# Chained single-head, dual, multi-head and linear attention with a feed-forward block

A Trainium2 kernel in raw Bass, and a series of changes to it. Each change is traced through the code, then its result is given.

The kernel takes two batches of a 128-channel 16x16 image through single-head attention, position and channel attention, eight-head attention, a convolutional linear attention and a feed-forward block. Each engine runs its own fixed list of stages, mostly `(stage, batch)` pairs, with a software-pipelined head loop of `STEPS + LAG` = 19 steps in the middle. Matmul results land in eight PSUM banks that the stages reuse, under names such as `LA` to `LD` in the late part, and the scalar and vector engines move them to SBUF. All ordering between engines comes from counted semaphores: an engine's instruction adds one per result, a DMA adds 16, and a consumer waits for a count that depends on batch, head or tap. The vector engine also orders its own dependent instructions through the running count `vec`.

## The inputs

The reference program's inputs, by name, type and shape:

~~~text
x: float32 [2, 128, 16, 16]
L0_conv_gamma: float32 [128]
L0_conv_beta: float32 [128]
L0_conv_wq: float32 [128, 128]
L0_conv_bq: float32 [128]
L0_conv_wk: float32 [128, 128]
L0_conv_bk: float32 [128]
L0_conv_wv: float32 [128, 128]
L0_conv_bv: float32 [128]
L0_conv_wp: float32 [128, 128]
L0_conv_bp: float32 [128]
L1_conv_Wq: float32 [16, 128]
L1_conv_bq: float32 [16]
L1_conv_Wk: float32 [16, 128]
L1_conv_bk: float32 [16]
L1_conv_Wv: float32 [128, 128]
L1_conv_bv: float32 [128]
L1_conv_gamma_pam: float32 [1]
L1_conv_gamma_cam: float32 [1]
L2_conv_Wq: float32 [192, 128]
L2_conv_Wk: float32 [192, 128]
L2_conv_Wv: float32 [128, 128]
L2_conv_Wout: float32 [128, 128]
L2_conv_bout: float32 [128]
L3_conv_norm_g: float32 [128, 1, 1]
L3_conv_q_w: float32 [128, 128]
L3_conv_q_dw: float32 [128, 1, 3, 3]
L3_conv_k_w: float32 [128, 128]
L3_conv_k_dw: float32 [128, 1, 3, 3]
L3_conv_v_w: float32 [128, 128]
L3_conv_v_dw: float32 [128, 1, 3, 3]
L3_conv_out_w: float32 [128, 128]
L3_conv_out_norm_g: float32 [128, 1, 1]
L3_conv_ff_g1: float32 [128, 1, 1]
L3_conv_ff_w1: float32 [256, 128]
L3_conv_ff_g2: float32 [256, 1, 1]
L3_conv_ff_w2: float32 [128, 256]
~~~

## The kernel

This version passes the check below. Parts that the changes do not touch are left out, as marked.

~~~python
import concourse.bass as bass
from concourse import mybir
from contextlib import ExitStack
NB = 2
C = 128
H = W = 16
N = H * W
NT = N // 128
CQ = C // 8
HEADS, D = 8, 16
QUAD = 32
HG = C // QUAD
NG = HEADS // HG
EMB = 64
HID = 2 * C
TAPS = 9
PARTS = 3
PAIRS = C // D
GN_GROUP = 4
EPS_GN, EPS_LN = 1e-6, 1e-5
PACK_A = [("gmean", C),
          ("gamma", 1), ("beta", 1), ("bq0", 1), ("bk0", 1), ("bv0", 1), ("bp0", 1),
# ... lines 23 to 25 left out
FIRST_A = PACK_A[:-5]
PACK_B = [("wqkT1", 2 * QUAD), ("wvT1", C),
          ("wqx", C), ("wkx", C), ("wqe", C), ("wke", C), ("emb", N), ("headcol", HEADS),
          ("wv2", C), ("wout", C)]
PACK_C = [("w1x1T", 3 * C), ("cmean", C), ("headmask", C), ("outwT", C), ("w1T", HID), ("w2T", HID), ("kdw", TAPS), ("vdw", TAPS)]
# ... lines 31 to 36 left out
def build(nc, x, pack_a, pack_b, pack_c, taps, out):
    fp32 = mybir.dt.float32
    ALU = mybir.AluOpType
    ACT = mybir.ActivationFunctionType
    AX = mybir.AxisListType
    with ExitStack() as ctx:
        def sb(name, shape):
            return ctx.enter_context(nc.sbuf_tensor(name, shape, fp32))
        def sb16(name, shape):
            return ctx.enter_context(nc.sbuf_tensor(name, shape, mybir.dt.bfloat16))
        def sem(name):
            return ctx.enter_context(nc.semaphore(name))
# ... lines 49 to 52 left out
        def A(name):
            return wa[:, at_a[name][0]:at_a[name][1]]
        def B(name):
            return wb[:, at_b[name][0]:at_b[name][1]]
        def K(name):
            return wc[:, at_c[name][0]:at_c[name][1]]
# ... lines 59 to 74 left out
        def per_batch(name, shape):
            return [sb(f"{name}_{b}", shape) for b in range(NB)]
# ... lines 77 to 104 left out
        stacks_dram = [nc.dram_tensor(f"stacks_{n}", (HEADS, D, PAIRS, N), mybir.dt.bfloat16, kind="Internal").ap() for n in "qk"]
# ... lines 106 to 110 left out
        LAG = 3
# ... lines 112 to 134 left out
        bank = [ctx.enter_context(nc.psum_tensor(f"bank{i}", [128, 512], fp32)) for i in range(8)]
        def tiles(t, n=NT):
            return t[:, :].rearrange("p (t c) -> p t c", t=n)
        LA, LB, LC, LD = (bank[6], bank[4]), (bank[3], bank[7]), (bank[2], bank[0]), (bank[5], bank[1])
        STEPS = NB * HEADS
# ... lines 140 to 143 left out
        CENTRE_FIRST = [(0, 0), (0, -1)] + [(dy, dx) for dy in (-1, 0, 1) for dx in (-1, 0, 1) if (dy, dx) not in ((0, 0), (0, -1))]
        def tap(name, dy, dx):
            return K(name)[:, 3 * (dy + 1) + dx + 1:3 * (dy + 1) + dx + 2]
        def shifted(dy, dx):
            return ((slice(max(0, -dy), H - max(0, dy)), slice(max(0, -dx), W - max(0, dx))),
                    (slice(max(0, dy), H + min(0, dy)), slice(max(0, dx), W + min(0, dx))))
        NAMES = """a2_in warm_set vec a_in x_in b_in c_in tap_in zeroed mhalf_set wg_done conv_w wpv_p wpv_w bias0_w gbv_w outw_c w1g_w w1c_w
# ... lines 151 to 191 left out
            def inverse_root(dst, src, ready, done, b, width):
                pool.wait_ge(ready, b + 1)
                nc.gpsimd.tensor_tensor(dst, src, mhalf[:, 0:width], ALU.pow).then_inc(done, 1)
# ... lines 195 to 215 left out
            def root(n, ready, done):
                return lambda b: inverse_root(rs3[b][:, n, :], ve3[b][:, n, :], ready, done, b, NT)
# ... lines 218 to 220 left out
                def stage(b):
                    for n in range(first, last):
                        (oy, ox), (iy, ix) = shifted(*CENTRE_FIRST[n])
                        pool.wait_ge(s["vprod_d"], TAPS * b + n + 1)
                        if n > 1:
                            pool.wait_ge(s["vsum_d"], (TAPS - 1) * b + n - 1)
                        nc.gpsimd.tensor_add(vacc[b][:, oy, ox], vacc[b][:, oy, ox], vprod[n - 1][:, iy, ix]).then_inc(s["vsum_d"], 1)
                return stage
            def rs2_widen(b):
                pool.wait_ge(s["rs2_d"], b + 1)
                nc.gpsimd.tensor_copy(rsx2[b][:, :, :, :], rsum2[b][:, :, :].unsqueeze(3).broadcast_to([128, NT, HEADS, D])).then_inc(s["rsx2_d"], 1)
# ... lines 232 to 235 left out
        def _(act):
# ... lines 237 to 243 left out
            def k0_evac(b):
                act.wait_ge(s["k0_p"], b + 1)
                nc.scalar.activation(k0[b][:, :], bank[4 * b + 1][:, 0:N], ACT.Identity, bias=A("bk0")).then_inc(s["k0_d"], 1)
            def v0_evac(b):
                act.wait_ge(s["v0_p"], b + 1)
                nc.scalar.activation(v0[b][:, :, :], tiles(bank[4 * b + 2], 4)[:, 0:NT, :], ACT.Copy).then_inc(s["v0_d"], 1)
            def exps0(b):
                exps(b, bank[4 * b + 3], p0, nmax[b][:, 0:NT], psum_[b][:, 0:NT], s["max0_d"], s["e0_d"])
            def p0T_evac(b):
                act.wait_ge(s["t0_p"], b + 1)
                nc.scalar.activation(pT0[b][:, :, :], tiles(bank[4 * b]), ACT.Copy).then_inc(s["pT0b_d"], 1)
            def rb0_evac(b):
                act.wait_ge(s["rb0_p"], b + 1)
                nc.scalar.activation(rb0[b][:, :], bank[4 * b + 1][:, 0:N], ACT.Copy).then_inc(s["rb0_d"], 1)
            def k1_evac(b):
                act.wait_ge(s["qk1_p"], b + 1)
                nc.scalar.activation(k1[b][:, :], bank[4 * b][QUAD:2 * QUAD, 0:N], ACT.Identity, bias=A("bk1")[0:QUAD, :]).then_inc(s["k1_d"], 1)
            def v1_evac(b):
                act.wait_ge(s["v1_p"], b + 1)
                nc.scalar.activation(v1[b][:, :, :], tiles(bank[4 * b + 3], 4)[:, 0:NT, :], ACT.Copy, scale=A("gpam")).then_inc(s["v1_d"], 1)
            def exps1(b):
                exps(b, bank[4 * b + 2], p1, nmax[b][:, NT:2 * NT], psum_[b][:, NT:2 * NT], s["max1_d"], s["e1_d"])
            def p1T_evac(b):
                act.wait_ge(s["t1_p"], b + 1)
                nc.scalar.activation(pT1[b][:, :, :], tiles(bank[4 * b]), ACT.Copy).then_inc(s["pT1b_d"], 1)
            def rb1_evac(b):
                act.wait_ge(s["rb1_p"], b + 1)
                nc.scalar.activation(rb1[b][:, :], bank[4 * b + 1][:, 0:N], ACT.Copy).then_inc(s["rb1_d"], 1)
            def pamT_evac(b):
                act.wait_ge(s["pamT_p"], b + 1)
                nc.scalar.activation(pamT[b][:, :, :], tiles(bank[4 * b], 4)[:, 0:NT, :], ACT.Copy).then_inc(s["pamT_d"], 1)
# ... lines 275 to 278 left out
            for stage, b in ((k0_evac, 0), (v0_evac, 0), (k0_evac, 1), (exps0, 0), (exps0, 1), (v0_evac, 1), (rb0_evac, 0), (p0T_evac, 1),
                             (rb0_evac, 1), (k1_evac, 0), (v1_evac, 0), (k1_evac, 1), (exps1, 0), (exps1, 1), (v1_evac, 1), (rb1_evac, 0),
                             (p1T_evac, 1), (rb1_evac, 1), (pamT_evac, 0), (pamT_evac, 1), (energy_exp, 0), (energy_exp, 1)):
                stage(b)
            def v2_evac(b):
                act.wait_ge(s["v2_p"], b + 1)
                act.wait_ge(s["v2_zeroed"], b + 1)
                heads = tiles(bank[4 * b + 2], 4)[:, 0:NT, :].rearrange("p t (i e d) -> p t i e d", i=HG, e=NG)
                padded = v2[b][:, :, :].rearrange("p t (g i e d) -> p t g i e d", g=NG, i=HG, e=NG)
                for g in range(NG):
                    nc.scalar.activation(padded[:, :, g, :, g, :], heads[:, :, :, g, :], ACT.Copy).then_inc(s["v2_d"], 1)
            def head_exps(u):
                b, h = head_of(u)
                act.wait_ge(s["max2_d"], u + 1)
                if u >= P2_RING:
                    act.wait_ge(s["t2_p"], u - P2_RING + 1)
                for t in range(NT):
                    nc.scalar.activation(p2[u % P2_RING][:, t, :], tiles(bank[u % S2_BANKS])[:, t, :], ACT.Exp,
                                         bias=nmax2[b][:, h, t:t + 1], accum_out=sum2[b][:, t, h:h + 1]).then_inc(s["e2_d"], 1)
            def head_evac(u):
                act.wait_ge(s["t2_p"], u + 1)
                if u >= PT2_RING:
                    act.wait_ge(s["pv2_p"], (u - PT2_RING) // HG + 1)
                nc.scalar.activation(pT2[u % PT2_RING][:, :, :], tiles(bank[4 + u % T2_BANKS]), ACT.Copy).then_inc(s["pT2o_d"], 1)
            def rb2_evac(b):
                act.wait_ge(s["rb2_p"], b + 1)
                nc.scalar.activation(rb2[b][:, :], LA[b][:, 0:N], ACT.Copy).then_inc(s["rb2_d"], 1)
            def rs2_widen(b):
                act.wait_ge(s["rs2_d"], b + 1)
                nc.scalar.activation(rsx2[b][:, :, :, :], rsum2[b][:, :, :].unsqueeze(3).broadcast_to([128, NT, HEADS, D]),
                                     ACT.Copy).then_inc(s["rsx2_d"], 1)
            def shift_edges(b):
                act.wait_ge(s["f_d"], b + 1)
                act.wait_ge(s["zeroed"], 3 * NB)
                nc.scalar.activation(fsh[0][b][:, 1:H + 1, 1:W], fsh[1][b][:, 1:H + 1, 0:W - 1], ACT.Copy).then_inc(s["f0_d"], 1)
                nc.scalar.activation(fsh[2][b][:, 1:H + 1, 0:W - 1], fsh[1][b][:, 1:H + 1, 1:W], ACT.Copy).then_inc(s["f2_d"], 1)
            def v_products(first, last):
                def stage(b):
                    act.wait_ge(s["v1x1_p"], b + 1)
                    act.wait_ge(s["t2_p"], STEPS)
                    for n in range(first, last):
                        if b and n:
                            act.wait_ge(s["vsum_d"], n)
                        dst = vprod[n - 1] if n else vacc[b][:, :, :]
                        nc.scalar.activation(dst, LC[b][:, 0:N].rearrange("p (h w) -> p h w", h=H), ACT.Copy,
                                             scale=tap("vdw", *CENTRE_FIRST[n])).then_inc(s["vprod_d"], 1)
                return stage
            def q_exp(b):
                act.wait_ge(s["qs_d"], b + 1)
                nc.scalar.activation(eq[b][:, :, :, :], qs[b][:, :, :, :], ACT.Exp).then_inc(s["eq_d"], 1)
            def k_exp(b):
                act.wait_ge(s["k3m_d"], b + 1)
                nc.scalar.activation(ek[b][:, :], kc[b][:, :], ACT.Exp, bias=nmk[b][:, :],
                                     accum_out=sumk[b][:, :]).then_inc(s["ek_d"], 1)
            def ekT_evac(b):
                act.wait_ge(s["ekT_p"], b + 1)
                nc.scalar.activation(ekT[b][:, :, :], tiles(LB[b], 4)[:, 0:NT, :], ACT.Copy).then_inc(s["ekT_d"], 1)
            def v3_evac(b):
                act.wait_ge(s["v3_p"], b + 1)
                nc.scalar.activation(v3[b][:, :, :], tiles(LD[b], 4)[:, 0:NT, :], ACT.Copy).then_inc(s["v3_d"], 1)
            def qT_evac(b):
                act.wait_ge(s["qT_p"], b + 1)
                nc.scalar.activation(qT[b][:, :], LB[b][:, 0:N], ACT.Copy).then_inc(s["qT_d"], 1)
            def o3_tanh(b):
                act.wait_ge(s["o3_p"], b + 1)
                nc.scalar.activation(th[b][:, :], LA[b][:, 0:N], ACT.Tanh, scale=0.5).then_inc(s["th_d"], 1)
            def yc_evac(b):
                act.wait_ge(s["yc_p"], b + 1)
                nc.scalar.activation(ycg[b][:, :], LC[b][:, 0:N], ACT.Copy, scale=A("out_norm_g")).then_inc(s["ycg_d"], 1)
            def gelu_table(b):
                act.wait_ge(s["mhalf_set"], 1)
                nc.scalar.activation(gelu_first[:, :], mhalf[:, 0:1], ACT.Gelu).then_inc(s["table_set"], 1)
# ... lines 351 to 356 left out
            def hT_evac(b):
                act.wait_ge(s["hT_p"], b + 1)
                nc.scalar.activation(hT3[b][:, :, :], tiles(LC[b]), ACT.Copy).then_inc(s["hT_d"], 1)
            def rb6_evac(b):
                act.wait_ge(s["rb6_p"], b + 1)
                nc.scalar.activation(rb4[b][:, :], LB[b][:, 0:N], ACT.Copy).then_inc(s["rb6_d"], 1)
            def first_parts(b):
                act.wait_ge(s["q2_d"], NB)
                act.wait_ge(s["k2_d"], NB)
                for n, src in enumerate((q2[1], k2[1])):
                    nc.scalar.activation(parts2[n][:, 0, :], src[:, :], ACT.Copy).then_inc(s["part_d"], 1)
            def second_parts(b):
                for n in range(2):
                    act.wait_ge(s["rest_d"], n + 1)
                    nc.scalar.activation(parts2[n][:, 1, :], rest2[n][:, :], ACT.Copy).then_inc(s["part_d"], 1)
            between = {11: rb2_evac, 17: shift_edges}
            v2_evac(0)
            first_parts(1)
            second_parts(1)
            for u in range(STEPS + LAG):
                if u >= LAG and (u - LAG) % 2:
                    head_evac(u - LAG)
                if u < STEPS:
                    head_exps(u)
                if u == 0:
                    v2_evac(1)
                if u in between:
                    between[u](0)
            for stage, b in ((rs2_widen, 1), (v_products(0, 4), 0), (rb2_evac, 1), (v_products(4, TAPS), 0), (k_exp, 0),
                             (shift_edges, 1), (q_exp, 0), (v_products(0, TAPS), 1), (ekT_evac, 0), (qT_evac, 0), (v3_evac, 0),
                             (k_exp, 1), (q_exp, 1), (ekT_evac, 1), (v3_evac, 1), (qT_evac, 1), (o3_tanh, 0),
                             (o3_tanh, 1), (gelu_table, 1), (yc_evac, 0), (yc_evac, 1), (gelu, 0), (gelu, 1), (hT_evac, 0), (hT_evac, 1), (rb6_evac, 0), (rb6_evac, 1)):
                stage(b)
        @block.vector
        def _(dve):
            counts = {}
            def vec_done(name):
                counts.setdefault(name, []).append(sum(len(c) for c in counts.values()) + 1)
            def vec_at(name, nth):
                return counts[name][nth - 1]
            def vec_last(name):
                return counts[name][-1]
            def norm_stats(b, n, src, ready, ve_d, count):
                for t in range(NT):
                    dve.wait_ge(ready, count(t))
                    nc.vector.bn_stats(st3[b][:, n, t, :], src(t)).then_inc(s["vec"], 1)
# ... lines 403 to 409 left out
            def row_max(b, scores, ready, nm, max_d):
                dve.wait_ge(ready, b + 1)
                nc.vector.tensor_reduce(nm, tiles(scores), AX.X, ALU.max, negate=True).then_inc(max_d, 1)
# ... lines 413 to 457 left out
            def max0(b):
                row_max(b, bank[4 * b + 3], s["s0_p"], nmax[b][:, 0:NT], s["max0_d"])
            def sums0(b):
                dve.wait_ge(s["e0_d"], NT * (b + 1))
                nc.vector.reciprocal(rsum0[b][:, :], psum_[b][:, 0:NT]).then_inc(s["rs0_d"], 1)
            def p0T_evac(b):
                dve.wait_ge(s["t0_p"], b + 1)
                nc.vector.tensor_copy(pT0[b][:, :, :], tiles(bank[4 * b])).then_inc(s["pT0_d"], 1)
            def centre_ff(b):
                dve.wait_ge(s["w2m_p"], 1)
# ... lines 468 to 479 left out
            def q1_evac(b):
                dve.wait_ge(s["qk1_p"], b + 1)
                nc.vector.tensor_scalar_add(q1[b][:, :], bank[4 * b][0:QUAD, 0:N], A("bq1")[0:QUAD, :]).then_inc(s["q1_d"], 1)
# ... lines 483 to 489 left out
            def max1(b):
                row_max(b, bank[4 * b + 2], s["s1_p"], nmax[b][:, NT:2 * NT], s["max1_d"])
            def sums1(b):
                dve.wait_ge(s["e1_d"], NT * (b + 1))
                nc.vector.reciprocal(rsum1[b][:, :], psum_[b][:, NT:2 * NT]).then_inc(s["rs1_d"], 1)
            def p1T_evac(b):
                dve.wait_ge(s["t1_p"], b + 1)
                nc.vector.tensor_copy(pT1[b][:, :, :], tiles(bank[4 * b])).then_inc(s["pT1_d"], 1)
# ... lines 498 to 522 left out
            def energy_min(b):
                dve.wait_ge(s["cen_p"], b + 1)
                nc.vector.tensor_reduce(cmin[b][:, :], bank[4 * b + 1][:, 0:C], AX.X, ALU.min).then_inc(s["min_d"], 1)
# ... lines 526 to 532 left out
            def ceT_evac(b):
                dve.wait_ge(s["ceT_p"], b + 1)
                nc.vector.tensor_copy(ceT[b][:, :], bank[4 * b + 2][:, 0:C]).then_inc(s["ceT_d"], 1)
# ... lines 536 to 560 left out
            def head_evac(u):
                dve.wait_ge(s["t2_p"], u + 1)
                if u >= PT2_RING:
                    dve.wait_ge(s["pv2_p"], (u - PT2_RING) // HG + 1)
                nc.vector.tensor_copy(pT2[u % PT2_RING][:, :, :], tiles(bank[4 + u % T2_BANKS])).then_inc(s["pT2e_d"], 1)
            def head_sums(b):
                dve.wait_ge(s["e2_d"], NT * HEADS * (b + 1))
                nc.vector.reciprocal(rsum2[b][:, :, :], sum2[b][:, :, :]).then_inc(s["rs2_d"], 1)
# ... lines 569 to 572 left out
            def x3_sum(b):
                dve.wait_ge(s["w2_p"], b + 1)
                dve.wait_ge(s["vec"], vec_at("xb2", b + 1))
                nc.vector.tensor_add(x3[b][:, :], LA[b][:, 0:N], xb2[b][:, :]).then_inc(s["x3_d"], 1)
            def x3_stats(b):
                norm_stats(b, 0, lambda t: tiles(LA[b], 4)[:, t, :], s["x3T_p"], s["ve3_d"], lambda t: b + 1)
                dve.wait_ge(s["mean3_p"], b + 1)
                nc.vector.tensor_sub(xc3[b][:, :], x3[b][:, :], LB[b][:, 0:N]).then_inc(s["xc3_d"], 1)
            def f_norm(b):
                dve.wait_ge(s["rb3_p"], b + 1)
                dve.wait_ge(s["xc3_d"], b + 1)
                dve.wait_ge(s["zeroed"], 3 * (b + 1))
                nc.vector.tensor_mul(fsh[1][b][:, 1:H + 1, :], xc3[b][:, :].rearrange("p (h w) -> p h w", h=H),
                                     LA[b][:, 0:N].rearrange("p (h w) -> p h w", h=H)).then_inc(s["f_d"], 1)
            def k_taps(b, first=0, last=TAPS):
                dve.wait_ge(s["k1x1_p"], b + 1)
                k1x1 = LB[b][:, 0:N].rearrange("p (h w) -> p h w", h=H)
                for n in range(first, last):
# ... lines 591 to 594 left out
                    if n >= 2:
                        dve.wait_ge(s["vec"], vec_at("ktap", TAPS * b + n - 1))
                    if n == 0:
                        nc.vector.tensor_scalar_mul(kacc[b][:, 0, :, :], k1x1, tap("kdw", dy, dx)).then_inc(s["vec"], 1)
                    else:
                        acc = kacc[b][:, n % 2, oy, ox]
                        nc.vector.scalar_tensor_tensor(acc, k1x1[:, iy, ix], tap("kdw", dy, dx), acc, ALU.mult, ALU.add).then_inc(s["vec"], 1)
                    vec_done("ktap")
                if last < TAPS:
                    return
                dve.wait_ge(s["vec"], vec_at("ktap", TAPS * (b + 1)))
                nc.vector.tensor_add(kc[b][:, :], kacc[b][:, 0, :, :].rearrange("p h w -> p (h w)"),
                                     kacc[b][:, 1, :, :].rearrange("p h w -> p (h w)")).then_inc(s["vec"], 1)
                vec_done("kc")
                dve.wait_ge(s["vec"], vec_at("kc", b + 1))
                nc.vector.tensor_reduce(nmk[b][:, :], kc[b][:, :], AX.X, ALU.max, negate=True).then_inc(s["k3m_d"], 1)
            def k_taps_0(b):
                k_taps(b, 0, 3)
            def k_taps_3(b):
                k_taps(b, 3, 6)
            def k_taps_6(b):
                k_taps(b, 6, 8)
            def k_taps_8(b):
                k_taps(b, 8, TAPS)
            def heads(t, b):
                return t[b][:, :, :].unsqueeze(3).broadcast_to([128, NT, HEADS, D])
            def q_max(b):
                dve.wait_ge(s["q3_p"], b + 1)
                q = tiles(LA[b], 4)[:, 0:NT, :].rearrange("p t (h d) -> p t h d", h=HEADS)
                nc.vector.tensor_reduce(mq[b][:, :, :], q, AX.X, ALU.max).then_inc(s["vec"], 1)
                vec_done("mq")
                dve.wait_ge(s["vec"], vec_at("mq", b + 1))
                nc.vector.tensor_tensor(qs[b][:, :, :, :], q, heads(mq, b), ALU.subtract).then_inc(s["qs_d"], 1)
            def q_norm(b):
                dve.wait_ge(s["eq_d"], b + 1)
                nc.vector.reduce_sum(sq[b][:, :, :], eq[b][:, :, :, :], AX.X).then_inc(s["vec"], 1)
# ... lines 631 to 635 left out
                nc.vector.tensor_tensor(qn[b][:, :, :, :], eq[b][:, :, :, :], heads(rq, b), ALU.mult).then_inc(s["qn_d"], 1)
            def k_sums(b):
                dve.wait_ge(s["ek_d"], b + 1)
                nc.vector.reciprocal(rsk[b][:, 0:1], sumk[b][:, :]).then_inc(s["vec"], 1)
# ... lines 640 to 642 left out
                vec_done("rk")
            def context(b):
                dve.wait_ge(s["ctx_p"], b + 1)
                dve.wait_ge(s["vec"], vec_at("rk", b + 1))
                nc.vector.scalar_tensor_tensor(cm[b][:, :], LC[b][:, 0:C], rsk[b][:, 1:2], K("headmask"),
                                               ALU.mult, ALU.mult).then_inc(s["cm_d"], 1)
            def silu(b):
                dve.wait_ge(s["th_d"], b + 1)
                nc.vector.scalar_tensor_tensor(s3[b][:, :], th[b][:, :], 1.0, LA[b][:, 0:N],
                                               ALU.add, ALU.mult).then_inc(s["s3_d"], 1)
            def y_stats(b):
                norm_stats(b, 1, lambda t: tiles(LD[b], 4)[:, t, :], s["yT_p"], s["ve4_d"], lambda t: b + 1)
            def x4_sum(b):
# ... lines 656 to 661 left out
            def x4_stats(b):
                norm_stats(b, 2, lambda t: tiles(LA[b], 4)[:, t, :], s["x4T_p"], s["ve5_d"], lambda t: b + 1)
            def h_stats(b):
                norm_stats(b, 3, lambda t: h3[b][:, t, :], s["h_d"], s["ve6_d"], lambda t: NT * b + t + 1)
            def y_sum(b):
                dve.wait_ge(s["ff_p"], b + 1)
                dve.wait_ge(s["rb6_d"], b + 1)
                nc.vector.tensor_mul(fo[b][:, :], LA[b][:, 0:N], rb4[b][:, :]).then_inc(s["vec"], 1)
                vec_done("fo")
                dve.wait_ge(s["vec"], vec_at("fo", b + 1))
# ... lines 672 to 680 left out
            between = {8: head_sums, 12: o2_norm, 13: x3_sum, 14: x3_stats, 16: f_norm}
            for u in range(STEPS + LAG):
                if u == 0:
                    rests(1)
                if u < STEPS:
                    head_max(u)
                if u == 0:
                    third_parts(1)
                if u == 1:
                    xb2_sums()
                if u >= LAG and (u - LAG) % 2 == 0:
                    head_evac(u - LAG)
                if u in between:
                    between[u](0)
            for stage, b in ((head_sums, 1), (k_taps_0, 0), (k_taps_3, 0), (o2_norm, 1), (k_taps_6, 0), (x3_sum, 1), (x3_stats, 1),
                             (k_taps_8, 0), (f_norm, 1), (q_max, 0), (k_sums, 0), (k_taps_0, 1), (q_norm, 0), (k_taps_3, 1), (k_taps_6, 1), (k_taps_8, 1),
                             (q_max, 1), (context, 0), (q_norm, 1), (k_sums, 1), (context, 1), (silu, 0), (silu, 1), (y_stats, 0), (y_stats, 1),
                             (x4_sum, 0), (x4_sum, 1), (x4_stats, 0), (x4_stats, 1), (h_stats, 0), (h_stats, 1), (y_sum, 0), (y_sum, 1)):
                stage(b)
        @block.tensor
        def _(pe):
            def spread(dst, rows, width=128):
                return nc.tensor.transpose(dst, rows, ident)
            def transposes(dst, src, done, ready=None, count=0):
                for t in range(NT):
                    if ready is not None:
                        pe.wait_ge(ready, count + t + 1)
                    for i in range(NT):
                        last = nc.tensor.transpose(tiles(dst)[:, i, t * 128:(t + 1) * 128],
                                                   src[:, t, i * 128:(i + 1) * 128], ident)
                last.then_inc(done, 1)
            def keep_clock(n, dst):
                for _ in range(n):
                    nc.tensor.matmul(dst[:, :], warm[:, 0:128], warm[:, :], start=True, stop=True)
# ... lines 715 to 723 left out
            nc.tensor.matmul(bank[3][:, C:C + 1], A("wpT0"), A("bv0"), start=True, stop=True).then_inc(s["wpv_p"], 1)
            def q0_product(b):
                pe.wait_ge(s["hn0_d"], b + 1)
                nc.tensor.matmul(bank[4 * b][:, 0:N], A("wqT0"), hn0[b][:, :], start=True, stop=True).then_inc(s["q0_p"], 1)
            def k0_product(b):
                nc.tensor.matmul(bank[4 * b + 1][:, 0:N], A("wkT0"), hn0[b][:, :], start=True, stop=True).then_inc(s["k0_p"], 1)
            def v0_product(b):
                pe.wait_ge(s["wpv_w"], 1)
                for t in range(NT):
                    last = nc.tensor.matmul(bank[4 * b + 2][:, t * C:(t + 1) * C], hn0[b][:, t * 128:(t + 1) * 128], wpvT[:, :],
                                            start=True, stop=True)
                last.then_inc(s["v0_p"], 1)
            def scores0(b):
                pe.wait_ge(s["q0_d"], b + 1)
                pe.wait_ge(s["k0_d"], b + 1)
# ... lines 739 to 742 left out
                last.then_inc(s["s0_p"], 1)
            def ff_means(b):
                pe.wait_ge(s["c_in"], 16)
                pe.wait_ge(s["w1g_w"], 1)
# ... lines 747 to 750 left out
                    last = nc.tensor.matmul(bank[5][:, HID:HID + C], K("cmean"), w2g[:, j, :], start=(j == 0), stop=(j == 1))
                last.then_inc(s["w2m_p"], 1)
            def p0_transposes(b):
                transposes(bank[4 * b], p0[b], s["t0_p"], s["e0_d"], NT * b)
            def row_scale(b, rs, rb_p):
                for t in range(NT):
                    last = spread(bank[4 * b + 1][:, t * 128:(t + 1) * 128], rs[b][:, t:t + 1].broadcast_to([128, 128]))
                last.then_inc(rb_p, 1)
            def scale0(b):
                pe.wait_ge(s["rs0_d"], b + 1)
                if b == 1:
                    pe.wait_ge(s["w2c_w"], 2)
                row_scale(b, rsum0, s["rb0_p"])
            def mix0(b):
                pe.wait_ge(s["v0_d"], b + 1)
                pe.wait_ge(s["pT0b_d"] if b else s["pT0_d"], 1)
                for i in range(NT):
                    last = nc.tensor.matmul(bank[4 * b + 2][:, 0:N], v0[b][:, i, :], pT0[b][:, i, :], start=(i == 0), stop=(i == NT - 1))
                last.then_inc(s["pv0_p"], 1)
            def qk1_product(b):
                pe.wait_ge(s["b_in"], 16)
                pe.wait_ge(s["x1_d"], b + 1)
                nc.tensor.matmul(bank[4 * b][0:2 * QUAD, 0:N], B("wqkT1"), x1[b][:, :], start=True, stop=True).then_inc(s["qk1_p"], 1)
            def v1_product(b):
                for t in range(NT):
                    last = nc.tensor.matmul(bank[4 * b + 3][:, t * C:(t + 1) * C], x1[b][:, t * 128:(t + 1) * 128], B("wvT1"),
                                            start=True, stop=True)
                last.then_inc(s["v1_p"], 1)
            def scores1(b):
                pe.wait_ge(s["q1_d"], b + 1)
                pe.wait_ge(s["k1_d"], b + 1)
# ... lines 782 to 784 left out
                last.then_inc(s["s1_p"], 1)
            def embedding(b):
                for n, we in enumerate(("wqe", "wke")):
                    last = nc.tensor.matmul(bank[5][:, n * N:(n + 1) * N], B(we)[0:EMB, :], B("emb")[0:EMB, :], start=True, stop=True)
                last.then_inc(s["emb_p"], 1)
            def p1_transposes(b):
                transposes(bank[4 * b], p1[b], s["t1_p"], s["e1_d"], NT * b)
            def scale1(b):
                pe.wait_ge(s["rs1_d"], b + 1)
                if b == 1:
                    pe.wait_ge(s["emb_d"], 1)
                row_scale(b, rsum1, s["rb1_p"])
            def mix1(b):
                pe.wait_ge(s["v1_d"], b + 1)
                pe.wait_ge(s["pT1b_d"] if b else s["pT1_d"], 1)
                for i in range(NT):
                    last = nc.tensor.matmul(bank[4 * b + 3][:, 0:N], v1[b][:, i, :], pT1[b][:, i, :], start=(i == 0), stop=(i == NT - 1))
# ... lines 802 to 813 left out
            def ce_transpose(b):
                pe.wait_ge(s["ce_d"], b + 1)
                nc.tensor.transpose(bank[4 * b + 2][:, 0:C], ce[b][:, :], ident).then_inc(s["ceT_p"], 1)
            def co_product(b):
                pe.wait_ge(s["ceT_d"], b + 1)
                nc.tensor.matmul(bank[4 * b + 3][:, 0:N], ceT[b][:, :], pam[b][:, :], start=True, stop=True).then_inc(s["co_p"], 1)
            def qk2(b):
                pe.wait_ge(s["x2_d"], b + 1)
                for n, (wx, done) in enumerate((("wqx", s["q2_p"]), ("wkx", s["k2_p"]))):
                    nc.tensor.matmul(bank[4 * b + n][:, 0:N], B(wx), x2[b][:, :], start=True, stop=True).then_inc(done, 1)
            def v2_product(b):
                for t in range(NT):
                    last = nc.tensor.matmul(bank[4 * b + 2][:, t * C:(t + 1) * C], x2[b][:, t * 128:(t + 1) * 128], B("wv2"),
                                            start=True, stop=True)
                last.then_inc(s["v2_p"], 1)
            for stage, b in ((q0_product, 0), (k0_product, 0), (v0_product, 0), (q0_product, 1), (k0_product, 1), (scores0, 0),
                             (scores0, 1), (v0_product, 1), (ff_means, 0), (p0_transposes, 0), (scale0, 0), (p0_transposes, 1), (mix0, 0), (scale0, 1),
                             (mix0, 1),
                             (qk1_product, 0), (v1_product, 0), (qk1_product, 1), (scores1, 0), (scores1, 1), (v1_product, 1), (embedding, 0),
                             (p1_transposes, 0), (scale1, 0), (p1_transposes, 1), (mix1, 0), (scale1, 1), (mix1, 1),
                             (pam_transposes, 0), (energy, 0), (pam_transposes, 1), (energy, 1), (ce_transpose, 0), (ce_transpose, 1),
                             (co_product, 0), (co_product, 1), (qk2, 0), (v2_product, 0), (qk2, 1)):
                stage(b)
            def head_scores(u):
                b, h = head_of(u)
                if u < S2_BANKS:
                    pe.wait_ge((s["q2_d"], s["k2_d"], s["v2_d"])[u], (1, 1, NG)[u])
                else:
                    pe.wait_ge(s["e2_d"], NT * (u - S2_BANKS + 1))
                if b == 0:
                    pe.wait_ge(s["k2_d"], 1)
                    pe.wait_ge(s["qh2_d"], u + 1)
                    queries, keys = qh2, k2[b][:, :]
                else:
                    pe.wait_ge(s[f"stacks{h % NG}_in"], 16 * 2)
# ... lines 849 to 853 left out
            def head_transposes(u):
                pe.wait_ge(s["e2_d"], NT * (u + 1))
                if u < T2_BANKS:
                    pe.wait_ge((s["q2_d"], s["k2_d"])[u], NB)
                else:
                    pe.wait_ge(s["pT2e_d"] if u % 2 == 0 else s["pT2o_d"], (u - T2_BANKS) // 2 + 1)
                transposes(bank[4 + u % T2_BANKS], p2[u % P2_RING], s["t2_p"])
            def group_mix(grp):
                b, g = divmod(grp, NG)
                pe.wait_ge(s["pT2e_d"], 2 * (grp + 1))
                pe.wait_ge(s["pT2o_d"], 2 * (grp + 1))
                pe.wait_ge(s["v2_d"], NG * (b + 1))
                for kt in range(NT):
                    for i in range(HG):
                        last = nc.tensor.matmul(bank[4 * b + 3][QUAD * i:QUAD * (i + 1), 0:N],
                                                v2[b][:, kt, g * C + QUAD * i:g * C + QUAD * (i + 1)],
                                                pT2[(grp * HG + i) % PT2_RING][:, kt, :], start=(g == 0 and kt == 0),
                                                stop=(g == NG - 1 and kt == NT - 1), tile_position=(0, QUAD * i), skip_group_check=True)
                last.then_inc(s["pv2_p"], 1)
            def keep_before_v(b):
                keep_clock(3, LD[b][:, :])
            def keep_before_rb4(b):
                keep_clock(3, LB[b][:, :])
            def keep_before_rb6(b):
                keep_clock(3, LB[b][:, :])
            def last_mix(b):
                group_mix(NG * (b + 1) - 1)
            def column_spread(dst, rows, done):
                for t in range(NT):
                    last = spread(dst[:, t * 128:(t + 1) * 128], rows(t))
                last.then_inc(done, 1)
            def rb2_spread(b):
                pe.wait_ge(s["rsx2_d"], b + 1)
                pe.wait_ge(s["v2_d"], NG * NB)
                column_spread(LA[b], lambda t: rsx2[b][:, t, :, :].rearrange("p h d -> p (h d)"), s["rb2_p"])
            def w2_out(b):
                pe.wait_ge(s["o2_d"], b + 1)
                nc.tensor.matmul(LA[b][:, 0:N], B("wout"), o2[b][:, :], start=True, stop=True).then_inc(s["w2_p"], 1)
            def x3_transposes(b):
                pe.wait_ge(s["x3_d"], b + 1)
                for t in range(NT):
                    last = nc.tensor.transpose(LA[b][:, t * C:(t + 1) * C], x3[b][:, t * 128:(t + 1) * 128], ident)
                last.then_inc(s["x3T_p"], 1)
                nc.tensor.matmul(LB[b][:, 0:N], K("cmean"), x3[b][:, :], start=True, stop=True).then_inc(s["mean3_p"], 1)
            def rb3_spread(b):
                pe.wait_ge(s["rs3_d"], b + 1)
                column_spread(LA[b], lambda t: rs3[b][:, 0, t:t + 1].broadcast_to([128, 128]), s["rb3_p"])
            def k_1x1(b):
                pe.wait_ge(s["f_d"], b + 1)
                nc.tensor.matmul(LB[b][:, 0:N], wg[:, 0:C], fsh[1][b][:, 1:H + 1, :].rearrange("p h w -> p (h w)"),
                                 start=True, stop=True).then_inc(s["k1x1_p"], 1)
            def conv(j, first, last):
                def stage(b):
                    pe.wait_ge(s["conv_w"], TAPS)
                    for n, (dx, dy) in enumerate((dx, dy) for dx in (1, 0, 2) for dy in range(3)):
                        if not first <= n < last:
                            continue
                        if dx == 0:
                            pe.wait_ge(s["f0_d"], b + 1)
                        if dx == 2:
                            pe.wait_ge(s["f2_d"], b + 1)
                        row = dy + j * (H // NT)
                        product = nc.tensor.matmul(LA[b][:, j * C:(j + 1) * C],
                                                   fsh[dx][b][:, row:row + H // NT, :].rearrange("p h w -> p (h w)"),
                                                   convw[:, 3 * dy + dx, :], start=(n == 0), stop=(n == TAPS - 1))
                    if j == NT - 1 and last == TAPS:
                        product.then_inc(s["q3_p"], 1)
                return stage
            def v_1x1(b):
                nc.tensor.matmul(LC[b][:, 0:N], wg[:, 2 * C:3 * C], fsh[1][b][:, 1:H + 1, :].rearrange("p h w -> p (h w)"),
                                 start=True, stop=True).then_inc(s["v1x1_p"], 1)
            def v_transposes(b):
                pe.wait_ge(s["vsum_d"], (TAPS - 1) * (b + 1))
                pe.wait_ge(s["pT2o_d"], STEPS // 2)
                for t in range(NT):
                    last = nc.tensor.transpose(LD[b][:, t * C:(t + 1) * C],
                                               vacc[b][:, t * (H // NT):(t + 1) * (H // NT), :].rearrange("p h w -> p (h w)"), ident)
                last.then_inc(s["v3_p"], 1)
            def ek_transposes(b):
                pe.wait_ge(s["ek_d"], b + 1)
                for t in range(NT):
                    last = nc.tensor.transpose(LB[b][:, t * C:(t + 1) * C], ek[b][:, t * 128:(t + 1) * 128], ident)
                last.then_inc(s["ekT_p"], 1)
            def ctx_product(b):
                pe.wait_ge(s["ekT_d"], b + 1)
# ... lines 939 to 941 left out
                last.then_inc(s["ctx_p"], 1)
            def q_transposes(b):
                pe.wait_ge(s["qn_d"], b + 1)
                pe.wait_ge(s["ekT_d"], b + 1)
# ... lines 946 to 949 left out
            def o3_product(b):
                pe.wait_ge(s["cm_d"], b + 1)
                pe.wait_ge(s["qT_d"], b + 1)
                nc.tensor.matmul(LA[b][:, 0:N], cm[b][:, :], qT[b][:, :], start=True, stop=True).then_inc(s["o3_p"], 1)
            def y_products(b):
                pe.wait_ge(s["outw_c"], 1)
# ... lines 956 to 973 left out
            def h_transposes(b):
                pe.wait_ge(s["h_d"], NT * (b + 1))
                transposes(LC[b], h3[b], s["hT_p"])
            def ff_product(b):
                pe.wait_ge(s["hT_d"], b + 1)
                for j in range(2):
                    last = nc.tensor.matmul(LA[b][:, 0:N], w2c[:, j, :], hT3[b][:, j, :], start=(j == 0), stop=(j == 1))
                last.then_inc(s["ff_p"], 1)
            def rb6_spread(b):
                pe.wait_ge(s["rs6_d"], b + 1)
                column_spread(LB[b], lambda t: rs3[b][:, 3, t:t + 1].broadcast_to([128, 128]), s["rb6_p"])
            keep_in_heads = {10: 2, 11: 3}
            between = {11: rb2_spread, 13: w2_out, 14: x3_transposes, 16: rb3_spread, 17: k_1x1}
            for u in range(STEPS + LAG):
                if u < STEPS:
                    head_scores(u)
                if u == 0:
                    v2_product(1)
                if u in keep_in_heads:
                    keep_clock(keep_in_heads[u], bank[6])
                if u >= LAG:
                    head_transposes(u - LAG)
                if u > LAG and (u - LAG - 1) % HG == HG - 1:
                    group_mix((u - LAG - 1) // HG)
                if u in between:
                    between[u](0)
            for stage, b in ((v_1x1, 0), (last_mix, 1), (rb2_spread, 1), (conv(0, 0, 5), 0), (w2_out, 1), (conv(0, 5, 8), 0), (x3_transposes, 1), (conv(0, 8, TAPS), 0), (conv(1, 0, 7), 0),
                             (rb3_spread, 1), (conv(1, 7, TAPS), 0), (k_1x1, 1), (v_1x1, 1), (conv(0, 0, TAPS), 1), (ek_transposes, 0), (conv(1, 0, TAPS), 1), (v_transposes, 0), (q_transposes, 0),
                             (keep_before_v, 1), (ctx_product, 0), (ek_transposes, 1), (keep_before_v, 1), (v_transposes, 1), (q_transposes, 1), (ctx_product, 1), (o3_product, 0),
                             (o3_product, 1), (y_products, 0), (y_products, 1), (keep_before_rb4, 1),
                             (rb4_spread, 0), (rb4_spread, 1), (h_products, 0), (h_products, 1), (keep_before_rb6, 1), (h_transposes, 0), (h_transposes, 1),
                             (ff_product, 0), (rb6_spread, 0), (keep_before_rb6, 1), (rb6_spread, 1), (ff_product, 1)):
                stage(b)
def _embedding():
    import numpy as np
    f = np.float32
    nf = nt = EMB // 4
    ln_x = np.concatenate([np.array([-2.0], f), np.log2(np.arange(1, H * nf, dtype=f))])
    ln_x = ln_x.reshape(H, nf).T * np.arange(1, nf + 1, dtype=f)[:, None]
    freq = np.stack([np.cos(ln_x), np.sin(ln_x)], axis=1).reshape(2 * nf, H).astype(f)
    k = np.arange(0, nt, dtype=f) + f(0.5)
    xs = np.arange(0, nt * W, dtype=f).reshape(W, nt).T
    theta = (k[:, None] * xs / f(W * nt) * f(6.283185307179586)).astype(f)
# ... lines 1017 to 1024 left out
    def pad(w):
        return np.concatenate([w, np.zeros((w.shape[0], QUAD - w.shape[1]), f)], axis=1)
# ... lines 1027 to 1057 left out
def kernel(**inputs):
# ... lines 1059 to 1064 left out
    for name, a in _layout(inputs).items():
        a = _np.ascontiguousarray(a)
        arrays[f"in_{name}"] = a
        args.append(nc.dram_tensor(f"in_{name}", a.shape, _mybir.dt.from_np(a.dtype), kind="ExternalInput").ap())
    args.append(nc.dram_tensor("out_0", (NB, C, H, W), _mybir.dt.float32, kind="ExternalOutput").ap())
# ... lines 1070 to 1072 left out
~~~

## The check

Each version is built for the chip and then run in the instruction-level simulator with its race detector on. The run must end, and the outputs must be finite and agree with the reference within bounds. A version can fail by a data race (a PSUM bank conflict among them), a semaphore race, a deadlock, NaN or inf, wrong values, a read of memory that it has not written, or a refusal by the build. The simulator fills memory that was never written with NaN and refuses most reads of bytes that still belong to an earlier tile.

## Change 1, to the kernel above

This one passes the check and is taken as given; later changes start from it.

~~~diff
--- before.py
+++ after.py
@@ -383,8 +383,8 @@
                 if u in between:
                     between[u](0)
             for stage, b in ((rs2_widen, 1), (v_products(0, 4), 0), (rb2_evac, 1), (v_products(4, TAPS), 0), (k_exp, 0),
-                             (shift_edges, 1), (q_exp, 0), (v_products(0, TAPS), 1), (ekT_evac, 0), (qT_evac, 0), (v3_evac, 0),
-                             (k_exp, 1), (q_exp, 1), (ekT_evac, 1), (v3_evac, 1), (qT_evac, 1), (o3_tanh, 0),
+                             (shift_edges, 1), (v_products(0, 2), 1), (q_exp, 0), (v_products(2, TAPS), 1), (ekT_evac, 0), (qT_evac, 0), (v3_evac, 0),
+                             (q_exp, 1), (k_exp, 1), (ekT_evac, 1), (v3_evac, 1), (qT_evac, 1), (o3_tanh, 0),
                              (o3_tanh, 1), (gelu_table, 1), (yc_evac, 0), (yc_evac, 1), (gelu, 0), (gelu, 1), (hT_evac, 0), (hT_evac, 1), (rb6_evac, 0), (rb6_evac, 1)):
                 stage(b)
         @block.vector
@@ -693,8 +693,8 @@
                 if u in between:
                     between[u](0)
             for stage, b in ((head_sums, 1), (k_taps_0, 0), (k_taps_3, 0), (o2_norm, 1), (k_taps_6, 0), (x3_sum, 1), (x3_stats, 1),
-                             (k_taps_8, 0), (f_norm, 1), (q_max, 0), (k_sums, 0), (k_taps_0, 1), (q_norm, 0), (k_taps_3, 1), (k_taps_6, 1), (k_taps_8, 1),
-                             (q_max, 1), (context, 0), (q_norm, 1), (k_sums, 1), (context, 1), (silu, 0), (silu, 1), (y_stats, 0), (y_stats, 1),
+                             (k_taps_8, 0), (f_norm, 1), (q_max, 0), (k_sums, 0), (k_taps_0, 1), (q_norm, 0), (k_taps_3, 1), (k_taps_6, 1), (q_max, 1),
+                             (k_taps_8, 1), (context, 0), (q_norm, 1), (k_sums, 1), (context, 1), (silu, 0), (silu, 1), (y_stats, 0), (y_stats, 1),
                              (x4_sum, 0), (x4_sum, 1), (x4_stats, 0), (x4_stats, 1), (h_stats, 0), (h_stats, 1), (y_sum, 0), (y_sum, 1)):
                 stage(b)
         @block.tensor
@@ -920,6 +920,7 @@
                         product.then_inc(s["q3_p"], 1)
                 return stage
             def v_1x1(b):
+                pe.wait_ge(s["f_d"], b + 1)
                 nc.tensor.matmul(LC[b][:, 0:N], wg[:, 2 * C:3 * C], fsh[1][b][:, 1:H + 1, :].rearrange("p h w -> p (h w)"),
                                  start=True, stop=True).then_inc(s["v1x1_p"], 1)
             def v_transposes(b):
@@ -998,7 +999,7 @@
                 if u in between:
                     between[u](0)
             for stage, b in ((v_1x1, 0), (last_mix, 1), (rb2_spread, 1), (conv(0, 0, 5), 0), (w2_out, 1), (conv(0, 5, 8), 0), (x3_transposes, 1), (conv(0, 8, TAPS), 0), (conv(1, 0, 7), 0),
-                             (rb3_spread, 1), (conv(1, 7, TAPS), 0), (k_1x1, 1), (v_1x1, 1), (conv(0, 0, TAPS), 1), (ek_transposes, 0), (conv(1, 0, TAPS), 1), (v_transposes, 0), (q_transposes, 0),
+                             (rb3_spread, 1), (conv(1, 7, TAPS), 0), (v_1x1, 1), (k_1x1, 1), (conv(0, 0, TAPS), 1), (ek_transposes, 0), (conv(1, 0, TAPS), 1), (v_transposes, 0), (q_transposes, 0),
                              (keep_before_v, 1), (ctx_product, 0), (ek_transposes, 1), (keep_before_v, 1), (v_transposes, 1), (q_transposes, 1), (ctx_product, 1), (o3_product, 0),
                              (o3_product, 1), (y_products, 0), (y_products, 1), (keep_before_rb4, 1),
                              (rb4_spread, 0), (rb4_spread, 1), (h_products, 0), (h_products, 1), (keep_before_rb6, 1), (h_transposes, 0), (h_transposes, 1),
~~~

## Change 2, on top of change 1

~~~diff
--- before.py
+++ after.py
@@ -826,11 +826,11 @@
                     last = nc.tensor.matmul(bank[4 * b + 2][:, t * C:(t + 1) * C], x2[b][:, t * 128:(t + 1) * 128], B("wv2"),
                                             start=True, stop=True)
                 last.then_inc(s["v2_p"], 1)
-            for stage, b in ((q0_product, 0), (k0_product, 0), (v0_product, 0), (q0_product, 1), (k0_product, 1), (scores0, 0),
-                             (scores0, 1), (v0_product, 1), (ff_means, 0), (p0_transposes, 0), (scale0, 0), (p0_transposes, 1), (mix0, 0), (scale0, 1),
-                             (mix0, 1),
-                             (qk1_product, 0), (v1_product, 0), (qk1_product, 1), (scores1, 0), (scores1, 1), (v1_product, 1), (embedding, 0),
-                             (p1_transposes, 0), (scale1, 0), (p1_transposes, 1), (mix1, 0), (scale1, 1), (mix1, 1),
+            for stage, b in ((q0_product, 0), (k0_product, 0), (v0_product, 0), (q0_product, 1), (scores0, 0), (k0_product, 1),
+                             (v0_product, 1), (scores0, 1), (p0_transposes, 0), (ff_means, 0), (scale0, 0), (mix0, 0), (p0_transposes, 1),
+                             (mix0, 1), (scale0, 1),
+                             (qk1_product, 0), (v1_product, 0), (qk1_product, 1), (scores1, 0), (v1_product, 1), (scores1, 1),
+                             (p1_transposes, 0), (embedding, 0), (scale1, 0), (mix1, 0), (p1_transposes, 1), (mix1, 1), (scale1, 1),
                              (pam_transposes, 0), (energy, 0), (pam_transposes, 1), (energy, 1), (ce_transpose, 0), (ce_transpose, 1),
                              (co_product, 0), (co_product, 1), (qk2, 0), (v2_product, 0), (qk2, 1)):
                 stage(b)
@@ -902,25 +902,23 @@
                 pe.wait_ge(s["f_d"], b + 1)
                 nc.tensor.matmul(LB[b][:, 0:N], wg[:, 0:C], fsh[1][b][:, 1:H + 1, :].rearrange("p h w -> p (h w)"),
                                  start=True, stop=True).then_inc(s["k1x1_p"], 1)
-            def conv(j, first, last):
-                def stage(b):
-                    pe.wait_ge(s["conv_w"], TAPS)
-                    for n, (dx, dy) in enumerate((dx, dy) for dx in (1, 0, 2) for dy in range(3)):
-                        if not first <= n < last:
-                            continue
-                        if dx == 0:
-                            pe.wait_ge(s["f0_d"], b + 1)
-                        if dx == 2:
-                            pe.wait_ge(s["f2_d"], b + 1)
-                        row = dy + j * (H // NT)
-                        product = nc.tensor.matmul(LA[b][:, j * C:(j + 1) * C],
-                                                   fsh[dx][b][:, row:row + H // NT, :].rearrange("p h w -> p (h w)"),
-                                                   convw[:, 3 * dy + dx, :], start=(n == 0), stop=(n == TAPS - 1))
-                    if j == NT - 1 and last == TAPS:
-                        product.then_inc(s["q3_p"], 1)
-                return stage
+            def conv(dst, b, j, done):
+                pe.wait_ge(s["conv_w"], TAPS)
+                for n, (dx, dy) in enumerate((dx, dy) for dx in (1, 0, 2) for dy in range(3)):
+                    if dx == 0 and dy == 0:
+                        pe.wait_ge(s["f0_d"], b + 1)
+                    if dx == 2 and dy == 0:
+                        pe.wait_ge(s["f2_d"], b + 1)
+                    row = dy + j * (H // NT)
+                    last = nc.tensor.matmul(dst[:, j * C:(j + 1) * C], fsh[dx][b][:, row:row + H // NT, :].rearrange("p h w -> p (h w)"),
+                                            convw[:, 3 * dy + dx, :], start=(n == 0), stop=(n == TAPS - 1))
+                if j == NT - 1:
+                    last.then_inc(done, 1)
+            def conv_q0(b):
+                conv(LA[b], b, 0, s["q3_p"])
+            def conv_q1(b):
+                conv(LA[b], b, 1, s["q3_p"])
             def v_1x1(b):
-                pe.wait_ge(s["f_d"], b + 1)
                 nc.tensor.matmul(LC[b][:, 0:N], wg[:, 2 * C:3 * C], fsh[1][b][:, 1:H + 1, :].rearrange("p h w -> p (h w)"),
                                  start=True, stop=True).then_inc(s["v1x1_p"], 1)
             def v_transposes(b):
@@ -992,14 +990,14 @@
                     v2_product(1)
                 if u in keep_in_heads:
                     keep_clock(keep_in_heads[u], bank[6])
+                if u > LAG and (u - LAG - 1) % HG == HG - 1:
+                    group_mix((u - LAG - 1) // HG)
                 if u >= LAG:
                     head_transposes(u - LAG)
-                if u > LAG and (u - LAG - 1) % HG == HG - 1:
-                    group_mix((u - LAG - 1) // HG)
                 if u in between:
                     between[u](0)
-            for stage, b in ((v_1x1, 0), (last_mix, 1), (rb2_spread, 1), (conv(0, 0, 5), 0), (w2_out, 1), (conv(0, 5, 8), 0), (x3_transposes, 1), (conv(0, 8, TAPS), 0), (conv(1, 0, 7), 0),
-                             (rb3_spread, 1), (conv(1, 7, TAPS), 0), (v_1x1, 1), (k_1x1, 1), (conv(0, 0, TAPS), 1), (ek_transposes, 0), (conv(1, 0, TAPS), 1), (v_transposes, 0), (q_transposes, 0),
+            for stage, b in ((v_1x1, 0), (last_mix, 1), (rb2_spread, 1), (conv_q0, 0), (w2_out, 1), (x3_transposes, 1), (conv_q1, 0),
+                             (rb3_spread, 1), (k_1x1, 1), (v_1x1, 1), (conv_q0, 1), (ek_transposes, 0), (conv_q1, 1), (v_transposes, 0), (q_transposes, 0),
                              (keep_before_v, 1), (ctx_product, 0), (ek_transposes, 1), (keep_before_v, 1), (v_transposes, 1), (q_transposes, 1), (ctx_product, 1), (o3_product, 0),
                              (o3_product, 1), (y_products, 0), (y_products, 1), (keep_before_rb4, 1),
                              (rb4_spread, 0), (rb4_spread, 1), (h_products, 0), (h_products, 1), (keep_before_rb6, 1), (h_transposes, 0), (h_transposes, 1),
~~~

The change reorders the early tensor-engine stages, places `group_mix` before `head_transposes`, makes each `conv` half one stage, and puts `k_1x1(1)` before a `v_1x1` without its `f_d` wait. Two things are to be checked: whether each bank written by the reordered stages, such as `bank[5]` in `ff_means` and `embedding`, has had its old contents read, and whether an earlier `f_d` wait covers every `v_1x1` read of `fsh[1]`.

`k0_evac(1)` reads `bank[5]` and brings `k0_d` to 2; `scores0(1)` waits for that and stands before `ff_means`. `scale0(1)` rewrites the bank only after `w2c_w` at 2. `embedding` follows `p1_transposes(0)`, which waits for `e1_d` at 2 from `exps1(0)`, four places behind `rb0_evac(1)` in the scalar engine's strict FIFO, so the old spread is read. Each `mix0` and `mix1` carries its own wait for the evacuation of its bank, `v0_d` or `v1_d` at `b + 1`. `v1_product(1)` reuses `bank[7]` after `p0_transposes(1)` saw `e0_d` at 4. `group_mix(0)` at step 7 needs heads 0 to 3, transposed at steps 3 to 6.

`k_1x1(0)` at step 17 waits for `f_d` at 1, before `v_1x1(0)`. `k_1x1(1)` waits for 2 directly before `v_1x1(1)`. The Trainium skill's page "TensorE: Matmul & The Clock Gate" says matmuls start in program order, and `fsh[1]` is the moving operand, so both reads follow those waits. In `conv`, the first tap of each shifted column group holds the wait for its three taps.

Verdict: it passes the check.

Result: the version passed the check.

## Change 3, on top of change 1

~~~diff
--- before.py
+++ after.py
@@ -920,7 +920,6 @@
                         product.then_inc(s["q3_p"], 1)
                 return stage
             def v_1x1(b):
-                pe.wait_ge(s["f_d"], b + 1)
                 nc.tensor.matmul(LC[b][:, 0:N], wg[:, 2 * C:3 * C], fsh[1][b][:, 1:H + 1, :].rearrange("p h w -> p (h w)"),
                                  start=True, stop=True).then_inc(s["v1x1_p"], 1)
             def v_transposes(b):
~~~

The change removes the `f_d` wait from `v_1x1` and leaves the stage order as it is, with `v_1x1(1)` ahead of `k_1x1(1)`. Two things are to be checked: whether another wait earlier in the tensor engine's order ensures that `f_norm(1)` has written `fsh[1][1]` before `v_1x1(1)` reads it, and whether all earlier reads of `bank[0]` have ended before `v_1x1(1)` writes `LC[1]`.

`rb3_spread(1)` and `conv(1, 7, TAPS)` of batch 0 stand directly ahead of `v_1x1(1)`. The first waits for `rs3_d` at 2, the second for `conv_w` at `TAPS` and `f2_d` at 1, which belongs to batch 0. On the tensor engine `f_d` at 2 is first awaited in `k_1x1(1)`, behind `v_1x1(1)`. `f_norm(1)` waits for `rb3_p` at 2, so it is ordered after the spread's transposes but not after the two convolution matmuls and the `v_1x1(1)` matmul that follow them.

Once the spread is done, the tensor engine has nothing more to wait for before it reads `fsh[1][1][:, 1:H + 1, :]`. `f_norm(1)` must first receive `rb3_p` and then write those same 256 columns on 128 partitions. Neither access is ordered against the other, so the matmul can read the old bytes while the write is still to come, and `v1x1_p` then releases a wrong product.

`LC[1]` is `bank[0]`. `head_transposes(15)` waited for `e2_d` at `NT * 16` = 32, so all exponentials have read it; this place holds. The unordered read and write of `fsh[1][1]` is a data race, harmful on a chip too.

Verdict: it fails with a data race.

Result: the version failed with a data race.

~~~text
RaceCondition: Single-core race (core 0)
WRITE(fsh1_1) without proper synchronization with prior op READ(fsh1_1) which is PE instruction #265, but this WRITE is only synchronized with PE instructions through #262.
Prior Instruction I-1284 :  PE Matmult out=[dt.float32@bank0_set:[[512, 128], [1, 256]]] in=[dt.float32@fsh1_1_set+16:[[288, 128], [1, 256]], dt.float32@wg_set+256:[[384, 128], [1, 128]]] start_tensor_calc=True stop_tensor_calc=True tile_size=(128, 128) tile_position=(0, 0)  update:S[v1x1_p]++1
Current Instruction I-710 : DVE TensorTensor wait:S[zeroed]>=6 out=[dt.float32@fsh1_1_set+16:[[288, 128], [1, 256]]] in=[dt.float32@xc3_1_set:[[256, 128], [1, 256]], dt.float32@bank4_set:[[512, 128], [1, 256]]] op=AluOpType.mult  update:S[f_d]++1
~~~

## Change 4, on top of change 1

~~~diff
--- before.py
+++ after.py
@@ -693,8 +693,8 @@
                 if u in between:
                     between[u](0)
             for stage, b in ((head_sums, 1), (k_taps_0, 0), (k_taps_3, 0), (o2_norm, 1), (k_taps_6, 0), (x3_sum, 1), (x3_stats, 1),
-                             (k_taps_8, 0), (f_norm, 1), (q_max, 0), (k_sums, 0), (k_taps_0, 1), (q_norm, 0), (k_taps_3, 1), (k_taps_6, 1), (q_max, 1),
-                             (k_taps_8, 1), (context, 0), (q_norm, 1), (k_sums, 1), (context, 1), (silu, 0), (silu, 1), (y_stats, 0), (y_stats, 1),
+                             (k_taps_8, 0), (f_norm, 1), (q_max, 0), (k_sums, 0), (k_taps_0, 1), (q_norm, 0), (k_taps_3, 1), (k_taps_6, 1), (k_taps_8, 1),
+                             (q_max, 1), (context, 0), (q_norm, 1), (k_sums, 1), (context, 1), (silu, 0), (silu, 1), (y_stats, 0), (y_stats, 1),
                              (x4_sum, 0), (x4_sum, 1), (x4_stats, 0), (x4_stats, 1), (h_stats, 0), (h_stats, 1), (y_sum, 0), (y_sum, 1)):
                 stage(b)
         @block.tensor
~~~

The change moves `k_taps_8(1)` ahead of `q_max(1)` on the vector engine, while the scalar engine keeps `q_exp(1)` ahead of `k_exp(1)`. Two things are to be checked: whether `qs_d` and `k3m_d` can both reach 2 without a circular wait between the two engines, and whether the `vec` counts from `vec_at` for `ktap`, `kc` and `mq` match the new issue order.

`k_taps_8(1)` needs `k1x1_p` at 2 from `k_1x1(1)` and its own `vec` counts, nothing from the scalar engine's batch-1 exponentials. `q_max(1)` needs `q3_p` at 2 from `conv(1, 0, TAPS)` of batch 1, whose scalar suppliers `k_exp(0)` and `shift_edges(1)` precede `q_exp(1)`. The vector engine therefore raises `k3m_d` to 2, then `qs_d` to 2, without waiting on either consumer. `q_exp(1)` passes on the second count, and `k_exp(1)` finds the first already there. `context(0)`, next on the vector engine, needs `ctx_p`, whose product depends on `ekT_evac(0)`, also ahead of `q_exp(1)`.

`vec_done` appends the running total at issue, so `vec_at` follows any order as each name is looked up after its own append. In `k_taps_8(1)` n is 8 and the lookup is entry 9 + 8 - 1 = 16 of `ktap`, which is tap 6 of batch 1, the last writer of `kacc[1][:, 0]`. Then `ktap` 18, `kc` 2 and, in `q_max(1)`, `mq` 2 are appended before they are awaited. VectorE's FIFO keeps counts and instructions aligned.

Verdict: it passes the check.

Result: the version passed the check.

## Change 5, on top of change 1

~~~diff
--- before.py
+++ after.py
@@ -383,8 +383,8 @@
                 if u in between:
                     between[u](0)
             for stage, b in ((rs2_widen, 1), (v_products(0, 4), 0), (rb2_evac, 1), (v_products(4, TAPS), 0), (k_exp, 0),
-                             (shift_edges, 1), (v_products(0, 2), 1), (q_exp, 0), (v_products(2, TAPS), 1), (ekT_evac, 0), (qT_evac, 0), (v3_evac, 0),
-                             (q_exp, 1), (k_exp, 1), (ekT_evac, 1), (v3_evac, 1), (qT_evac, 1), (o3_tanh, 0),
+                             (shift_edges, 1), (q_exp, 0), (v_products(0, TAPS), 1), (ekT_evac, 0), (qT_evac, 0), (v3_evac, 0),
+                             (k_exp, 1), (q_exp, 1), (ekT_evac, 1), (v3_evac, 1), (qT_evac, 1), (o3_tanh, 0),
                              (o3_tanh, 1), (gelu_table, 1), (yc_evac, 0), (yc_evac, 1), (gelu, 0), (gelu, 1), (hT_evac, 0), (hT_evac, 1), (rb6_evac, 0), (rb6_evac, 1)):
                 stage(b)
         @block.vector
~~~

The change rejoins batch 1's `v_products` into one stage after `q_exp(0)` and puts `k_exp(1)` before `q_exp(1)` on the scalar engine, while the vector engine keeps `q_max(1)` before `k_taps_8(1)`. Two things are to be checked: whether the `k3m_d` and `qs_d` waits form no cycle across the engines, and whether `vprod` and `vacc` writes stay ordered with the pool sums through `vprod_d` and `vsum_d`.

`q_max(1)` needs `q3_p` at 2 from `conv(1, 0, TAPS)` of batch 1; `k_taps_8(1)` behind it needs `k1x1_p` at 2 and earlier `vec` counts. The convolution needs `shift_edges(1)` for `f0_d` and `f2_d`, and `ek_transposes(0)` ahead of it needs `k_exp(0)`; both scalar stages precede `k_exp(1)`. So the vector engine raises `qs_d` and then `k3m_d` to 2 without either batch-1 exponential. `k_exp(1)` waits for the later of the two counts, and `q_exp(1)` finds its own already present. `q_norm(1)` and `k_sums(1)`, which consume the results, come after both vector stages.

The rejoined stage runs taps 0 to 8 of batch 1 and raises `vprod_d` from 9 to 18. Tap 0 writes `vacc[1]`, which batch 0 does not use. Tap n from 1 up waits for `vsum_d` at n, the increment of Pool's batch-0 sum that read `vprod[n - 1]`; the batch-0 products it needs are all earlier on the scalar engine. Pool's first batch-1 sum waits for `vprod_d` at 9 + 1 + 1 = 11, and ScalarE's strict FIFO makes that count cover `vacc[1]` and `vprod[0]`.

Verdict: it passes the check.

Result: the version passed the check.
